# A change to a kernel

A Trainium2 kernel in raw Bass. Each change is traced through the code before it is run; then its result is given, and at the end why.

## The inputs

From the reference program:

~~~python
kernel_name = 'mk_xattn_ffn_d1_seqx_r2_7a18c0'
~~~

The reference program's inputs, by name, type and shape:

~~~text
x: float32 [16, 512, 512]
ctx_1024: float32 [16, 77, 512]
mask_Bx1xSxS2_ik0: int32 [16, 1, 512, 77]
L0_xattn_w_q: float32 [512, 512]
L0_xattn_b_q: float32 [512]
L0_xattn_w_k: float32 [512, 512]
L0_xattn_b_k: float32 [512]
L0_xattn_w_v: float32 [512, 512]
L0_xattn_b_v: float32 [512]
L0_xattn_w_out: float32 [512, 512]
L0_xattn_b_out: float32 [512]
L0_ffn_ln_gamma: float32 [512]
L0_ffn_ln_beta: float32 [512]
L0_ffn_fc1_q: int32 [512, 2048]
L0_ffn_fc1_scales: float32 [4, 2048]
L0_ffn_fc1_bias: float32 [2048]
L0_ffn_fc2_q: int32 [2048, 512]
L0_ffn_fc2_scales: float32 [16, 512]
L0_ffn_fc2_bias: float32 [512]
~~~

## The kernel

This version passes the check below. Parts that the changes do not touch are left out, as marked.

~~~python
from contextlib import ExitStack
import concourse.bass as bass
from concourse import mybir
F32 = mybir.dt.float32
F32R = mybir.dt.float32r
I32 = mybir.dt.int32
# ... lines 7 to 12 stand in the diff
BATCH, SEQ, DM = 16, 512, 512
KEYS = 77
HEADS, DK = 16, 32
FF = 2048
EPS = 1e-5
ZERO_POINT = 128.0
# ... lines 19 to 21 left out
KT = DM // P
HG = P // DK
GK = HG * KEYS
NF = FF // P
CUTS = (0, 103, 206, GK)
CTX = BATCH * KEYS
CHUNK_B = 4
CHUNK = CHUNK_B * KEYS
LAST = BATCH - 1
# ... lines 31 to 39 left out
def wait(eng, sem, value):
    if isinstance(value, int) and value <= 0:
        return
    eng.wait_ge(sem, value)
def by_parity(b, par):
    return b - par if par else b
def one(ap, b):
    return ap[b:b + 1] if isinstance(b, int) else ap[bass.ds(b, 1)]
def keys_and_values(nc, outer, ctxT, wT, b_k, b_v, k_dram, v_dram, w_q, w_o, k_diag, v_diag):
    ROWS = [(r, min(P, CTX - r)) for r in range(0, CTX, P)]
    NR = len(ROWS)
    NC = BATCH // CHUNK_B
    with ExitStack() as ctx:
        def sb(name, shape, dt=F32):
            return ctx.enter_context(nc.sbuf_tensor(name, shape, dt))
        def sem(name):
            return ctx.enter_context(nc.semaphore(name))
# ... lines 57 to 66 left out
        bank = [ctx.enter_context(nc.psum_tensor(f"kv_bank{i}", [P, 512], F32)) for i in range(4)]
        split_to = [w_k, w_v, w_q, w_o]
        factor = [1.0, 1.0, SCALE, 1.0]
        w_in = [sem(f"w_in{i}") for i in range(4)]
        c_in = [sem(f"ctx_in{i}") for i in range(NC)]
        bias_in = sem("kv_bias_in")
        w_hi, w_lo = sem("kv_w_hi"), sem("kv_w_lo")
        c_hi, c_lo = sem("ctx_hi"), sem("ctx_lo")
        full = sem("kv_full")
        k_hi, k_lo = sem("k_hi"), sem("k_lo")
        v_sum, v_hi, v_lo = sem("v_sum"), sem("v_hi"), sem("v_lo")
        k_kept = [sem(f"k_kept{i}") for i in range(2)]
        v_kept = [sem(f"v_kept{i}") for i in range(2)]
        block = ctx.enter_context(nc.Block())
        NK = NC * KT
        @block.sync
        def _(sp):
# ... lines 84 to 95 left out
            for c in range(2, NC):
                sp.wait_ge(c_lo, c - 1)
# ... lines 98 to 101 left out
            for n in range(NK):
                c, g = n // KT, n % KT
                sp.wait_ge(k_lo, n + 1)
                for part in (HI, LO):
                    sp.dma_start(
                        k_dram[c * CHUNK_B:(c + 1) * CHUNK_B, :, part, g, :].rearrange("b p k -> p b k").bitcast(F32),
                        k_out[n % 2][:, part, :].rearrange("p (b k) -> p b k", k=KEYS).bitcast(F32),
# ... lines 109 to 122 left out
        def _(act):
            def hi_w(i):
                act.wait_ge(w_in[i], 16)
                nc.scalar.activation(split_to[i][:, HI, :, :], raw[i % 2][:, :, :], ACT.Copy,
                                     scale=factor[i]).then_inc(w_hi, 1)
            def hi_ctx(c):
                act.wait_ge(c_in[c], 16)
                nc.scalar.activation(ctx_s[:, HI, :, c * CHUNK:(c + 1) * CHUNK], ctx_raw[c % 2][:, :, :],
                                     ACT.Copy).then_inc(c_hi, 1)
# ... lines 132 to 147 left out
            for r, (row, rows) in enumerate(ROWS):
# ... lines 149 to 151 left out
                nc.scalar.activation(v_out[r % 2][0:rows, HI, :], v32[r % 2][0:rows, :], ACT.Copy).then_inc(v_hi, 1)
        @block.vector
        def _(dve):
            def lo_w(i):
                dve.wait_ge(w_hi, i + 1)
                nc.vector.scalar_tensor_tensor(
                    out=split_to[i][:, LO, :, :], in0=raw[i % 2][:, :, :], scalar=factor[i],
                    in1=split_to[i][:, HI, :, :].bitcast(F32), op0=ALU.mult, op1=ALU.subtract).then_inc(w_lo, 1)
            def lo_ctx(c):
                dve.wait_ge(c_hi, c + 1)
                cols = slice(c * CHUNK, (c + 1) * CHUNK)
                nc.vector.tensor_tensor(ctx_s[:, LO, :, cols], ctx_raw[c % 2][:, :, :],
                                        ctx_s[:, HI, :, cols].bitcast(F32), ALU.subtract).then_inc(c_lo, 1)
# ... lines 165 to 170 left out
            for n in range(NK):
                g = n % KT
                dve.wait_ge(k_hi, n + 1)
                nc.vector.scalar_tensor_tensor(
                    out=k_out[n % 2][:, LO, :], in0=bank[n % 4][:, 0:CHUNK], scalar=bk[:, g:g + 1],
                    in1=k_out[n % 2][:, HI, :].bitcast(F32), op0=ALU.add, op1=ALU.subtract).then_inc(k_lo, 1)
                if n in (4, 8):
                    lo_w(1 + n // 4)
            def lo_v(r):
                rows = ROWS[r][1]
                dve.wait_ge(v_hi, r + 1)
                nc.vector.tensor_tensor(v_out[r % 2][0:rows, LO, :], v32[r % 2][0:rows, :],
                                        v_out[r % 2][0:rows, HI, :].bitcast(F32), ALU.subtract).then_inc(v_lo, 1)
            for r, (row, rows) in enumerate(ROWS):
                dve.wait_ge(full, NK + r + 1)
                wait(dve, v_lo, r - 1)
                nc.vector.tensor_tensor(v32[r % 2][0:rows, :], bank[(NK + r) % 4][0:rows, :], bv[0:rows, :],
                                        ALU.add).then_inc(v_sum, 1)
# ... lines 189 to 192 left out
        def _(pe):
            for n in range(NK):
# ... lines 195 to 197 left out
                if g == 0:
                    pe.wait_ge(c_lo, c + 1)
                if n >= 4:
                    pe.wait_ge(k_lo, n - 3)
                for i, (s, m) in enumerate(PASSES):
                    for k in range(KT):
                        mm = nc.tensor.matmul(bank[n % 4][:, 0:CHUNK], w_k[:, s, k, g * P:(g + 1) * P],
                                              ctx_s[:, m, k, c * CHUNK:(c + 1) * CHUNK],
                                              start=(i == 0 and k == 0), stop=(i == 2 and k == KT - 1))
                mm.then_inc(full, 1)
            pe.wait_ge(w_lo, 2)
            for r, (row, rows) in enumerate(ROWS):
# ... lines 210 to 213 left out
                for i, (s, m) in enumerate(PASSES):
                    for k in range(KT):
                        mm = nc.tensor.matmul(bank[(NK + r) % 4][0:rows, :], ctx_s[:, s, k, row:row + rows],
                                              w_v[:, m, k, :],
                                              start=(i == 0 and k == 0), stop=(i == 2 and k == KT - 1))
                mm.then_inc(full, 1)
# ... lines 220 to 241 left out
def attention(nc, x, mask, b_q, b_o, ident_dram, k_dram, v_dram, x2_dram, w_q, w_o, k_diag, v_diag):
    with ExitStack() as ctx:
        def sb(name, shape, dt=F32):
            return ctx.enter_context(nc.sbuf_tensor(name, shape, dt))
        def sem(name):
            return ctx.enter_context(nc.semaphore(name))
# ... lines 248 to 271 left out
        score = ctx.enter_context(nc.psum_tensor("score", [P, TT, 512], F32))
        work = [ctx.enter_context(nc.psum_tensor(f"work{i}", [P, 512], F32)) for i in range(2)]
        tbank = [ctx.enter_context(nc.psum_tensor(f"tbank{i}", [P, 512], F32)) for i in range(2)]
        const_in = sem("const_in")
        x_in = sem("x_in")
        mask_in, k_in, v_in = ([sem(f"{n}{i}") for i in range(2)] for n in ("mask_in", "k_in", "v_in"))
        res_in = [sem(f"res_in{t}") for t in range(TT)]
        x2_out = [sem(f"x2_out{t}") for t in range(TT)]
        half_set, ln_own, var_done, rstd_done, ln_done, xn_done = (
            sem(n) for n in ("half_set", "ln_own", "var_done", "rstd_done", "ln_done", "xn_done"))
        bias_done, res_ready = sem("bias_done"), sem("res_ready")
        work_full, work_free = sem("work_full"), sem("work_free")
        t_full, t_hi, t_lo = sem("t_full"), sem("t_hi"), sem("t_lo")
        x_hi, q_hi, a_hi = sem("x_hi"), sem("q_hi"), sem("a_hi")
        score_full, masked, peaked, bq_done = (sem(n) for n in ("score_full", "masked", "peaked", "bq_done"))
        exp_done, totalled, inverted, normed = (sem(n) for n in ("exp_done", "totalled", "inverted", "normed"))
        block = ctx.enter_context(nc.Block())
        def run(eng, start, body, end):
            start()
            body(0, 0)
            body(1, 1)
            with eng.Fori(1, BATCH // 2 - 1) as pair:
                body(pair * 2, 0)
                body(pair * 2 + 1, 1)
            body(BATCH - 2, 0)
            body(LAST, 1)
            end()
        def exists(b):
            return not isinstance(b, int) or 0 <= b < BATCH
        @block.sync
        def _(sp):
# ... lines 303 to 342 left out
            def start():
                load_x(0)
                sp.dma_start(ident[:, :], ident_dram).then_inc(const_in, 16)
                sp.dma_start(bq_in[:, :], b_q).then_inc(const_in, 16)
                sp.dma_start(bo[:, :], b_o.partition_broadcast(P)).then_inc(const_in, 16)
                load_mask(0, 0)
                load_k(0, 0)
                load_x(1)
                load_k(1, 1)
                load_mask(1, 1)
                load_v(0, 0)
            def body(b, par):
                load_res(b - 1, 0)
                load_x(b + 2)
                load_res(b - 1, 1)
                load_res(b - 1, 2)
                load_k(b + 2, par)
                store_x2(b - 2, 3)
                load_v(b + 1, 1 - par)
                load_res(b - 1, 3)
                load_mask(b + 2, par)
                for t in range(3):
                    store_x2(b - 1, t)
            def end():
                store_x2(LAST - 1, 3)
                for t in range(TT):
                    load_res(LAST, t)
                for t in range(TT):
                    store_x2(LAST, t)
                for t in range(TT):
                    sp.wait_ge(x2_out[t], 16 * BATCH)
            run(sp, start, body, end)
        @block.gpsimd
        def _(pool):
# ... lines 377 to 383 left out
            def add_bo(b, t):
                if exists(b):
                    pool.wait_ge(res_in[t], b * 16 + 16)
                    nc.gpsimd.tensor_tensor(res[:, t, :], res[:, t, :], bo[:, :], ALU.add).then_inc(res_ready, 1)
# ... lines 388 to 393 left out
            def start():
                nc.gpsimd.memset(minus_half[:, :], -0.5).then_inc(half_set, 1)
                pool.wait_ge(half_set, 1)
                finish_ln(0)
                finish_ln(1)
                norm(0, 0)
                pool.wait_ge(const_in, 48)
            def body(b, par):
                norm(b, 1)
                add_bo(b - 1, 0)
                norm(b, 2)
                add_bo(b - 1, 1)
                norm(b, 3)
                finish_ln(b + 2)
                add_bo(b - 1, 2)
                norm(b + 1, 0)
                add_bo(b - 1, 3)
            def end():
                for t in range(TT):
                    add_bo(LAST, t)
            run(pool, start, body, end)
        @block.scalar
        def _(act):
# ... lines 417 to 422 left out
            def x_his(b, k):
                if exists(b):
# ... lines 425 to 427 left out
                    nc.scalar.activation(xT[:, HI, k, :], tbank[bank_of(f"A{k}", b)][:, :],
                                         ACT.Copy).then_inc(x_hi, 1)
# ... lines 430 to 435 left out
            def t_his(b, g, t):
# ... lines 437 to 443 left out
                nc.scalar.activation(pT[0:n, g % 2, HI, t, :], tbank[bank_of(f"T{g}{t}", b)][0:n, :],
                                     ACT.Copy).then_inc(t_hi, 1)
            def exps(b, g, t):
                if exists(b):
                    if t == 0:
                        act.wait_ge(peaked, b * KT + (g + 1))
# ... lines 450 to 455 left out
            def a_his(b, par, g):
                if exists(b):
# ... lines 458 to 460 left out
                    nc.scalar.activation(aT[:, par, HI, g, :], work[bank_of(f"V{g}", b)][:, :],
                                         ACT.Copy).then_inc(a_hi, 1)
            def start():
                make_xn(0, range(TT))
                for k in range(KT):
                    x_his(0, k)
                act.wait_ge(bq_done, 1)
                for g in range(KT):
                    q_his(0, g)
                make_xn(1, range(TT))
                for t in range(TT):
                    exps(0, 0, t)
                for k in range(KT):
                    x_his(1, k)
                for t in range(TT):
                    exps(0, 1, t)
            def body(b, par):
                for g in range(KT):
                    eb, eg = (b, g + 2) if g < 2 else (b + 1, g - 2)
                    t_his(b, g, 0)
                    t_his(b, g, 1)
                    exps(eb, eg, 0)
                    exps(eb, eg, 1)
                    t_his(b, g, 2)
                    exps(eb, eg, 2)
                    q_his(b + 1, g)
                    if g == 2:
                        make_xn(b + 2, (0, 1))
                    exps(eb, eg, 3)
                    if g == 2:
                        make_xn(b + 2, (2, 3))
                    if g == 3:
                        for k in range(KT):
                            x_his(b + 2, k)
                    if g == 0:
                        a_his(b - 1, 1 - par, 3)
                    else:
                        a_his(b, par, g - 1)
            def end():
                a_his(LAST, 1, 3)
            run(act, start, body, end)
        @block.vector
        def _(dve):
# ... lines 504 to 510 left out
            def layernorm(b):
                if exists(b):
# ... lines 513 to 517 left out
                    nc.vector.tensor_scalar(var_eps[:, :], mv[:, :, 1], EPS, None, ALU.add).then_inc(var_done, 1)
# ... lines 519 to 524 left out
            def x_los(b, k):
                if exists(b):
                    dve.wait_ge(x_hi, b * KT + (k + 1))
                    nc.vector.tensor_tensor(xT[:, LO, k, :], tbank[bank_of(f"A{k}", b)][:, :],
                                            xT[:, HI, k, :].bitcast(F32), ALU.subtract).then_inc(t_lo, 1)
            def q_los(b, g):
                if exists(b):
                    dve.wait_ge(q_hi, b * KT + (g + 1))
                    nc.vector.scalar_tensor_tensor(
                        out=qT[:, g % 2, LO, :], in0=work[bank_of(f"Q{g}", b)][:, :], scalar=bq[:, g:g + 1],
                        in1=qT[:, g % 2, HI, :].bitcast(F32), op0=ALU.add, op1=ALU.subtract).then_inc(work_free, 1)
            def t_los(b, g, t):
                n = CUTS[t + 1] - CUTS[t]
                dve.wait_ge(t_hi, (b * KT + g) * 3 + (t + 1))
                nc.vector.tensor_tensor(pT[0:n, g % 2, LO, t, :], tbank[bank_of(f"T{g}{t}", b)][0:n, :],
                                        pT[0:n, g % 2, HI, t, :].bitcast(F32), ALU.subtract).then_inc(t_lo, 1)
            def a_los(b, par, g):
                if exists(b):
                    dve.wait_ge(a_hi, b * KT + (g + 1))
                    nc.vector.tensor_tensor(aT[:, par, LO, g, :], work[bank_of(f"V{g}", b)][:, :],
                                            aT[:, par, HI, g, :].bitcast(F32), ALU.subtract).then_inc(work_free, 1)
            def mask_scores(b, par, g):
                if exists(b):
# ... lines 548 to 552 left out
                    nc.vector.tensor_tensor(
# ... lines 554 to 556 left out
                        ALU.add).then_inc(masked, 1)
            def by_head(g):
                return prob[:, g, :, :].rearrange("p t (h k) -> p (t h) k", k=KEYS)
            def peaks(b, g):
                if exists(b):
                    dve.wait_ge(masked, b * KT + (g + 1))
                    nc.vector.tensor_reduce(neg_peak[:, g, :], by_head(g), AX.X, ALU.max,
                                            negate=True).then_inc(peaked, 1)
            def totals(b, g):
                if exists(b):
                    dve.wait_ge(exp_done, b * KT + (g + 1))
                    nc.vector.tensor_reduce(total[:, g, :], by_head(g), AX.X, ALU.add).then_inc(totalled, 1)
                    dve.wait_ge(totalled, b * KT + (g + 1))
                    nc.vector.reciprocal(inv[:, g, :], total[:, g, :]).then_inc(inverted, 1)
            def project(b, t):
                if exists(b):
                    dve.wait_ge(work_full, ordinal(f"O{t}", b) + 1)
                    dve.wait_ge(res_ready, b * TT + (t + 1))
                    nc.vector.tensor_tensor(res[:, t, :], work[bank_of(f"O{t}", b)][:, :], res[:, t, :],
                                            ALU.add).then_inc(work_free, 1)
            def start():
                nc.vector.memset(carrier[:, 0:1], 0.0)
                token_stats(0, range(TT))
                layernorm(0)
                dve.wait_ge(const_in, 48)
                nc.vector.tensor_scalar(bq[:, :], bq_in[:, :], SCALE, None, ALU.mult).then_inc(bq_done, 1)
                make_bias(0, 0)
                for k in range(KT):
                    x_los(0, k)
                dve.wait_ge(bq_done, 1)
                q_los(0, 0)
                q_los(0, 1)
                mask_scores(0, 0, 0)
                q_los(0, 2)
                peaks(0, 0)
                mask_scores(0, 0, 1)
                q_los(0, 3)
                token_stats(1, range(TT))
                layernorm(1)
                peaks(0, 1)
                mask_scores(0, 0, 2)
                peaks(0, 2)
                for k in range(KT):
                    x_los(1, k)
                totals(0, 0)
                totals(0, 1)
            def body(b, par):
                for g in range(KT):
                    t_los(b, g, 0)
                    t_los(b, g, 1)
                    if g == 0:
                        mask_scores(b, par, 3)
                    else:
                        mask_scores(b + 1, 1 - par, g - 1)
                    t_los(b, g, 2)
                    if g == 0:
                        peaks(b, 3)
                    else:
                        peaks(b + 1, g - 1)
                    q_los(b + 1, g)
                    if g == 3:
                        x_los(b + 2, 0)
                        x_los(b + 2, 1)
                    if g == 0:
                        project(b - 2, 3)
                        make_bias(b + 1, 1 - par)
                        token_stats(b + 2, (0, 1))
                        totals(b, 2)
                        a_los(b - 1, 1 - par, 3)
                    else:
                        project(b - 1, g - 1)
                        if g == 1:
                            token_stats(b + 2, (2, 3))
                            totals(b, 3)
                            layernorm(b + 2)
                        else:
                            totals(b + 1, g - 2)
                        if g == 3:
                            x_los(b + 2, 2)
                            x_los(b + 2, 3)
                        a_los(b, par, g - 1)
            def end():
                project(LAST - 1, 3)
                a_los(LAST, 1, 3)
                for t in range(TT):
                    project(LAST, t)
            run(dve, start, body, end)
        @block.tensor
        def _(pe):
# ... lines 646 to 651 left out
            def transpose_x(b, k):
                if exists(b):
# ... lines 654 to 656 left out
                    for t in range(TT):
                        mm = nc.tensor.transpose(to[:, t * P:(t + 1) * P], x_sb[:, t, k * P:(k + 1) * P],
                                                 ident[:, :])
                    mm.then_inc(t_full, 1)
            def queries(b, g):
                if exists(b):
# ... lines 663 to 665 left out
                    for i, (s, m) in enumerate(PASSES):
                        for k in range(KT):
                            mm = nc.tensor.matmul(to[:, :], w_q[:, s, k, g * P:(g + 1) * P], xT[:, m, k, :],
                                                  start=(i == 0 and k == 0), stop=(i == 2 and k == KT - 1))
                    mm.then_inc(work_full, 1)
            def scores(b, par, g):
                if exists(b):
# ... lines 673 to 676 left out
                    for t in range(TT):
                        for i, (s, m) in enumerate(PASSES):
                            mm = nc.tensor.matmul(score[:, t, 0:GK], qT[:, g % 2, s, t * P:(t + 1) * P],
                                                  k_diag[:, par, m * KT + g, :], start=(i == 0), stop=(i == 2))
                    mm.then_inc(score_full, 1)
            def transpose_p(b, g, t):
# ... lines 683 to 685 left out
                for tt in range(TT):
                    mm = nc.tensor.transpose(to[0:CUTS[t + 1] - CUTS[t], tt * P:(tt + 1) * P],
                                             prob[:, g, tt, CUTS[t]:CUTS[t + 1]], ident[:, :])
                mm.then_inc(t_full, 1)
            def weigh_values(b, par, g):
                if exists(b):
# ... lines 692 to 695 left out
                    for t in range(3):
                        n = CUTS[t + 1] - CUTS[t]
                        for i, (s, m) in enumerate(PASSES):
                            mm = nc.tensor.matmul(to[:, :], v_diag[0:n, par, t, s * KT + g, :],
                                                  pT[0:n, g % 2, m, t, :],
                                                  start=(t == 0 and i == 0), stop=(t == 2 and i == 2))
                    mm.then_inc(work_full, 1)
            def project(b, par, t):
                if exists(b):
# ... lines 705 to 707 left out
                    for i, (s, m) in enumerate(PASSES):
                        for g in range(KT):
                            mm = nc.tensor.matmul(to[:, :], aT[:, par, s, g, t * P:(t + 1) * P], w_o[:, m, g, :],
                                                  start=(i == 0 and g == 0), stop=(i == 2 and g == KT - 1))
                    mm.then_inc(work_full, 1)
            def start():
                pe.wait_ge(const_in, 48)
                for k in range(KT):
                    transpose_x(0, k)
                queries(0, 0)
                queries(0, 1)
                scores(0, 0, 0)
                queries(0, 2)
                scores(0, 0, 1)
                queries(0, 3)
                scores(0, 0, 2)
                for k in range(KT):
                    transpose_x(1, k)
            def body(b, par):
                for g in range(KT):
                    transpose_p(b, g, 0)
                    transpose_p(b, g, 1)
                    if g == 0:
                        scores(b, par, 3)
                    else:
                        scores(b + 1, 1 - par, g - 1)
                    transpose_p(b, g, 2)
                    queries(b + 1, g)
                    if g == 0:
                        project(b - 2, par, 3)
                        weigh_values(b - 1, 1 - par, 3)
                    else:
                        if g == 3:
                            transpose_x(b + 2, 0)
                            transpose_x(b + 2, 1)
                        project(b - 1, 1 - par, g - 1)
                        if g == 3:
                            transpose_x(b + 2, 2)
                            transpose_x(b + 2, 3)
                        weigh_values(b, par, g - 1)
            def end():
                project(LAST - 1, 0, 3)
                weigh_values(LAST, 1, 3)
                for t in range(TT):
                    project(LAST, 1, t)
            run(pe, start, body, end)
def feed_forward(nc, x2_dram, out, ident_dram, gamma, beta, q1, s1, b1, q2, s2, b2):
    with ExitStack() as ctx:
        def sb(name, shape, dt=F32):
            return ctx.enter_context(nc.sbuf_tensor(name, shape, dt))
        def sem(name):
# ... lines 759 to 770 stand in the diff
        b1_col = sb("b1_col", [P, NF])
        b2_half = sb("b2_half", [P, DM])
        x2 = sb("x2", [P, 2, TT, DM])
        h = sb("h", [P, TT, DM])
        h_f = sb("h_f", [P, 2, SEQ])
        stats, mv = sb("stats3", [P, TT, 6]), sb("mv3", [P, TT, 2])
# ... lines 777 to 779 left out
        h_scale, h_shift = rstds[:, 1, :], sb("h_shift", [P, TT])
        u_scale, u_shift = sb("u_scale", [P, TT]), sb("u_shift", [P, TT])
        y = sb("y", [P, 2, SEQ])
        th = sb("th", [P, 2, SEQ])
        a = sb("a", [P, 2, 2, SEQ], F32R)
        acc = ctx.enter_context(nc.psum_tensor("acc", [P, TT, 512], F32))
# ... lines 786 to 792 stand in the diff
            sem(n) for n in ("half_set3", "ln_own3", "var_done3", "rstd_done3", "ln_done3"))
        h_done, r_done, res_done = sem("h_done"), sem("r_done"), sem("res_done")
        h_full, h_scaled, h_hi, h_lo = sem("h_full"), sem("h_scaled"), sem("h_hi"), sem("h_lo")
        g_full, y_begun, added, th_done, a_done, a_hi, a_lo = (
            sem(n) for n in ("g_full", "y_begun", "added", "th_done", "a_done", "a_hi3", "a_lo3"))
        f2_done, acc_full, out_ready = sem("f2_done"), sem("acc_full"), sem("out_ready")
        block = ctx.enter_context(nc.Block())
        AHEAD = 2
# ... lines 801 to 803 left out
        NEXT_H = {10: 0, 11: 1, 12: 2, 13: 3}
        NEXT_RES = {12: (0, 1), 13: (2, 3)}
        H_EARLY = (0, 1)
        def run(eng, start, body, end):
            start()
            body(0, 0)
            body(1, 1)
            with eng.Fori(1, BATCH // 2 - 1) as pair:
                body(pair * 2, 0)
                body(pair * 2 + 1, 1)
            body(BATCH - 2, 0)
            body(LAST, 1)
            end()
        def exists(b):
            return not isinstance(b, int) or 0 <= b < BATCH
        def first(b):
            return isinstance(b, int) and b == 0
        def back(b, f, steps):
            return (b, f - steps) if f >= steps else (b - 1, f - steps + NF)
        @block.sync
        def _(sp):
# ... lines 825 to 836 left out
            def load_w(f):
                if f >= LOADS:
                    sp.wait_ge(w2_lo, f - LOADS + 1)
                cols = slice(f * P, (f + 1) * P)
                sp.dma_start(w1_codes[:, :, cols], q1.rearrange("(k p) n -> p k n", p=P)[:, :, cols]
                             ).then_inc(w_in[f % LOADS], 16)
                sp.dma_start(w2_codes[:, LO, f, :], q2[cols, :]).then_inc(w_in[f % LOADS], 16)
                sp.dma_start(w2_f[:, HI, f, :], s2[f, :].partition_broadcast(P)).then_inc(w_in[f % LOADS], 16)
            def start():
                load_x2(0, 0)
                load_w(0)
                for to, of in ((ident, ident_dram), (gam, gamma), (bet, beta), (b1_col, b1)):
                    sp.dma_start(to[:, :], of).then_inc(const_in, 16)
                sp.dma_start(s1_col[:, :, :], s1).then_inc(const_in, 16)
                load_w(1)
                sp.dma_start(b2_half[:, :], b2.partition_broadcast(P)).then_inc(const_in, 16)
                load_w(2)
                load_x2(1, 1)
                for f in range(3, NF):
                    load_w(f)
            def body(b, par):
                if not first(b):
                    store(b - 1, 1 - par)
                    load_x2(b + 1, 1 - par)
            def end():
                store(LAST, 1)
                for i in range(2):
                    sp.wait_ge(out_kept[i], 8 * TT * BATCH)
            run(sp, start, body, end)
        @block.gpsimd
        def _(pool):
            def residual(b, par):
                if exists(b):
                    for t in range(TT):
                        pool.wait_ge(r_done, b * TT + (t + 1))
                        nc.gpsimd.tensor_tensor(x2[:, par, t, :], x2[:, par, t, :], b2_half[:, :],
                                                ALU.add).then_inc(res_done, 1)
            def finish_ln(b):
                if exists(b):
# ... lines 876 to 878 left out
                                            ALU.pow).then_inc(rstd_done, 1)
                    pool.wait_ge(rstd_done, b + 1)
                    nc.gpsimd.tensor_tensor(h_shift[:, :], neg_mean[:, :], h_scale, ALU.mult).then_inc(ln_done, 1)
                    nc.gpsimd.tensor_tensor(u_shift[:, :], neg_mean[:, :], rstds[:, 0, :], ALU.mult).then_inc(ln_done, 1)
                    nc.gpsimd.tensor_scalar(u_scale[:, :], rstds[:, 0, :], 1.0, None, ALU.add).then_inc(ln_done, 1)
# ... lines 884 to 898 stand in the diff
            def start():
                nc.gpsimd.memset(minus_half[:, :, :], -0.5).then_inc(half_set, 1)
# ... lines 901 to 922 stand in the diff
            def make_h(b, par, tiles):
                if exists(b):
                    if tiles[0] == 0:
                        act.wait_ge(ln_done, b * 3 + 3)
                        if exists(b - 1):
                            act.wait_ge(h_full, b * KT)
                    for t in tiles:
                        nc.scalar.activation(h[:, t, :], x2[:, par, t, :], ACT.Identity,
                                             scale=rstds[:, 1, t:t + 1], bias=h_shift[:, t:t + 1]).then_inc(h_done, 1)
            def make_r(b, par, tiles):
                if exists(b):
                    for t in tiles:
# ... lines 935 to 937 left out
            def h_his(b, par, k):
                if exists(b):
                    act.wait_ge(h_full, b * KT + (k + 1))
                    wait(act, h_lo, b * KT + (k - 1))
                    nc.scalar.activation(h_f[:, k % 2, :], g_bank[k][:, :], ACT.Identity,
                                         scale=gam[:, k:k + 1], bias=bet[:, k:k + 1]).then_inc(h_scaled, 1)
                    act.wait_ge(h_scaled, b * KT + (k + 1))
                    if k == 0 and exists(b - 2):
# ... lines 946 to 951 stand in the diff
            def begin(b, f):
                n = b * NF + f
                act.wait_ge(g_full, n * KT + 1)
                wait(act, a_lo, n - 1)
                nc.scalar.activation(y[:, f % 2, :], g_bank[0][:, :], ACT.Identity, scale=s1_col[:, 0, f:f + 1],
                                     bias=b1_col[:, f:f + 1]).then_inc(y_begun, 1)
            def tanh(b, f):
                if exists(b):
                    act.wait_ge(added, (b * NF + (f + 1)) * ADDS)
                    nc.scalar.activation(th[:, f % 2, :], y[:, f % 2, :], ACT.Tanh, scale=0.5).then_inc(th_done, 1)
            def a_his(b, f):
                if exists(b):
                    n = b * NF + f
                    act.wait_ge(a_done, n + 1)
                    wait(act, f2_done, n - 1)
                    nc.scalar.activation(a[:, f % 2, HI, :], y[:, f % 2, :], ACT.Copy).then_inc(a_hi, 1)
            def start():
                act.wait_ge(const_in, 96)
                make_h(0, 0, range(TT))
                split_w(0)
                for k in range(KT):
                    h_his(0, 0, k)
                split_w(1)
                make_r(0, 0, range(TT))
            def body(b, par):
                for f in range(NF):
                    if f - 1 in NEXT_H and NEXT_H[f - 1] not in H_EARLY:
                        h_his(b + 1, 1 - par, NEXT_H[f - 1])
                    begin(b, f)
                    tanh(*back(b, f, 1))
                    a_his(*back(b, f, 1))
                    if f in NEXT_H and NEXT_H[f] in H_EARLY:
                        h_his(b + 1, 1 - par, NEXT_H[f])
                    if first(b) and f + AHEAD < NF:
                        split_w(f + AHEAD)
                    if f in NEXT_ROWS:
                        make_h(b + 1, 1 - par, NEXT_ROWS[f])
                    if f in NEXT_RES:
                        make_r(b + 1, 1 - par, NEXT_RES[f])
            def end():
                tanh(LAST, NF - 1)
                a_his(LAST, NF - 1)
            run(act, start, body, end)
        @block.vector
        def _(dve):
            def token_stats(b, par, tiles):
                if exists(b):
                    if tiles[0] == 0:
                        dve.wait_ge(x2_in[par], by_parity(b, par) * 8 + 16)
                        wait(dve, ln_done, b * 3)
                    for t in tiles:
                        nc.vector.bn_stats(stats[:, t, :], x2[:, par, t, :]).then_inc(own, 1)
            def layernorms(b):
                if exists(b):
# ... lines 1006 to 1011 left out
                    nc.vector.tensor_scalar(var_eps[:, 0, :], var, EPS, None, ALU.add).then_inc(var_done, 1)
                    nc.vector.tensor_scalar(var_eps[:, 1, :], var, 1.0 + EPS, EPS * EPS,
                                            ALU.mult, ALU.add).then_inc(var_done, 1)
                    nc.vector.tensor_scalar(neg_mean[:, :], mean, -1.0, None, ALU.mult).then_inc(var_done, 1)
            def split_w(f):
                dve.wait_ge(w2_hi, f + 1)
# ... lines 1018 to 1023 stand in the diff
                if k == 1:
                    dve.wait_ge(y_begun, n + 1)
                else:
                    dve.wait_ge(added, n * ADDS + (k - 1))
                nc.vector.scalar_tensor_tensor(out=y[:, f % 2, :], in0=g_bank[k][:, :], scalar=s1_col[:, k, f:f + 1],
                                               in1=y[:, f % 2, :], op0=ALU.mult, op1=ALU.add).then_inc(added, 1)
            def activate(b, f):
                if exists(b):
                    dve.wait_ge(th_done, b * NF + (f + 1))
                    nc.vector.scalar_tensor_tensor(out=y[:, f % 2, :], in0=th[:, f % 2, :], scalar=1.0,
                                                   in1=y[:, f % 2, :], op0=ALU.add, op1=ALU.mult).then_inc(a_done, 1)
            def a_los(b, f):
                if exists(b):
                    dve.wait_ge(a_hi, b * NF + (f + 1))
                    nc.vector.tensor_tensor(a[:, f % 2, LO, :], y[:, f % 2, :], a[:, f % 2, HI, :].bitcast(F32),
                                            ALU.subtract).then_inc(a_lo, 1)
            def outputs(b, par, tiles):
                if exists(b):
                    for t in tiles:
                        if t < TT - 1:
                            dve.wait_ge(acc_full, b * (TT - 1) + (t + 1))
                        else:
                            dve.wait_ge(f2_done, b * NF + NF)
                        dve.wait_ge(res_done, b * TT + (t + 1))
                        nc.vector.tensor_tensor(x2[:, par, t, :], acc[:, t, :], x2[:, par, t, :],
                                                ALU.add).then_inc(out_ready, 1)
            def start():
                nc.vector.memset(carrier[:, 0:1], 0.0)
                dve.wait_ge(const_in, 96)
# ... lines 1053 to 1060 stand in the diff
                        outputs(b - 1, 1 - par, (2,))
                    add_group(b, f, 1)
                    if f == 2:
                        outputs(b - 1, 1 - par, (3,))
                    activate(*back(b, f, 1))
                    add_group(b, f, 2)
                    if f == 1:
                        outputs(b - 1, 1 - par, (0,))
                    a_los(*back(b, f, 1))
                    if f == 1:
# ... lines 1071 to 1077 stand in the diff
                        layernorms(b + 1)
            def end():
                activate(LAST, NF - 1)
                a_los(LAST, NF - 1)
                outputs(LAST, 1, range(TT))
            run(dve, start, body, end)
        @block.tensor
        def _(pe):
            def transpose_h(b, k):
                if exists(b):
                    if k == 0:
                        pe.wait_ge(h_done, b * TT + TT)
                    for t in range(TT):
                        mm = nc.tensor.transpose(g_bank[k][:, t * P:(t + 1) * P], h[:, t, k * P:(k + 1) * P],
                                                 ident[:, :])
                    mm.then_inc(h_full, 1)
            def group_used(b, f, k):
                if k == 0:
# ... lines 1096 to 1114 stand in the diff
                n = b * NF + f
                pe.wait_ge(a_lo, n + 1)
                if first(b):
                    pe.wait_ge(w2_lo, f + 1)
                for t in range(TT):
                    if f == 0 and exists(b - 1):
                        pe.wait_ge(out_ready, b * TT + (t - 3))
                    for i, (s, m) in enumerate(PASSES):
                        mm = nc.tensor.matmul(acc[:, t, :], a[:, f % 2, s, t * P:(t + 1) * P], w2[:, m, f, :],
                                              start=(f == 0 and i == 0), stop=(f == NF - 1 and i == 2))
                    if f == NF - 1 and t < TT - 1:
                        mm.then_inc(acc_full, 1)
                mm.then_inc(f2_done, 1)
            def next_h(b, f):
                if exists(b + 1):
                    group_used(b, f, NEXT_H[f])
                    transpose_h(b + 1, NEXT_H[f])
            def start():
# ... lines 1133 to 1150 stand in the diff
    v_dram = nc.dram_tensor("v_kept_dram", (CTX, 2 * DM), F32R, kind="Internal").ap()
    x2_dram = nc.dram_tensor("x2_kept_dram", (BATCH, SEQ, DM), F32, kind="Internal").ap()
    with ExitStack() as ctx:
        w_q = ctx.enter_context(nc.sbuf_tensor("w_q", [P, 2, KT, DM], F32R))
        w_o = ctx.enter_context(nc.sbuf_tensor("w_o", [P, 2, KT, DM], F32R))
        k_diag = ctx.enter_context(nc.sbuf_tensor("k_diag", [P, 2, 2 * KT, GK], F32R))
        v_diag = ctx.enter_context(nc.sbuf_tensor("v_diag", [P, 2, 3, 2 * KT, P], F32R))
# ... lines 1158 to 1160 left out
def kernel(x, ctx_1024, mask_Bx1xSxS2_ik0, L0_xattn_w_q, L0_xattn_b_q, L0_xattn_w_k, L0_xattn_b_k, L0_xattn_w_v,
# ... lines 1162 to 1168 left out
    arrays = {
        "x": x,
        "ctxT": np.asarray(ctx_1024).reshape(CTX, DM).T,
        "mask": np.asarray(mask_Bx1xSxS2_ik0).reshape(BATCH, SEQ, KEYS),
# ... lines 1173 to 1184 left out
        "fc1_scales": np.asarray(L0_ffn_fc1_scales).reshape(KT, NF, P).transpose(2, 0, 1),
# ... lines 1186 to 1196 left out
    out = nc.dram_tensor("out_x", (BATCH, SEQ, DM), F32, kind="ExternalOutput").ap()
    xattn_ffn(nc, *args, out)
    return run_bass_kernel_spmd(nc, [given], core_ids=[0]).results[0]["out_x"]
~~~

## The check

Each version is built for the chip and then run in the instruction-level simulator with its race detector on. The run must end, and the outputs must be finite and agree with the reference within bounds. A version can fail by a data race, a semaphore race, a deadlock, NaN or inf, wrong values, a read of memory that it has not written, or a refusal by the build. The simulator fills memory that was never written with NaN and refuses most reads of bytes that still belong to an earlier tile.

## Change 1, to the kernel above

~~~diff
--- before.py
+++ after.py
@@ -7,6 +7,7 @@
 ALU = mybir.AluOpType
 ACT = mybir.ActivationFunctionType
 AX = mybir.AxisListType
+RMAX = bass.bass_isa.ReduceOp.max
 P = 128
 HI, LO = 0, 1
 PASSES = ((HI, HI), (HI, LO), (LO, HI))
@@ -759,12 +760,17 @@
             return ctx.enter_context(nc.semaphore(name))
         ident = sb("ident3", [P, P])
         w1_at = nc.sbuf_base
-        w1 = sb("w1", [P, KT, FF], F32R)
+        w1_lo = sb("w1_lo", [P, KT, FF], F32R)
         w1_codes = nc.alloc_sbuf_tensor_at("w1_codes", [P, KT, FF], I32, offset=w1_at)
+        w1_f = nc.alloc_sbuf_tensor_at("w1_f", [P, KT, FF], F32, offset=w1_at)
         w2_at = nc.sbuf_base
         w2 = sb("w2", [P, 2, NF, DM], F32R)
         w2_codes = nc.alloc_sbuf_tensor_at("w2_codes", [P, 2, NF, DM], I32, offset=w2_at)
         w2_f = nc.alloc_sbuf_tensor_at("w2_f", [P, 2, NF, DM], F32, offset=w2_at)
+        w1_hi = sb("w1_hi", [P, KT, FF], F32R)
+        lo_peak = sb("lo_peak", [P, NF * KT])
+        row_peak, any_peak = sb("row_peak", [P, 1]), sb("any_peak", [P, 1])
+        lo_used = sb("lo_used", [P, 1], I32)
         hT = [sb(f"hT{i}", [P, 2, KT, SEQ], F32R) for i in range(2)]
         gam, bet = sb("gamma_col", [P, KT]), sb("beta_col", [P, KT])
         s1_col = sb("s1_col", [P, KT, NF])
@@ -786,7 +792,10 @@
         g_bank = [ctx.enter_context(nc.psum_tensor(f"g_bank{k}", [P, 512], F32)) for k in range(KT)]
         const_in, b2_done = sem("const_in3"), sem("b2_done")
         w_in = [sem(f"w_in3_{i}") for i in range(LOADS)]
-        w1_done, q_f, w_f, w2_hi, w2_lo = (sem(n) for n in ("w1_done", "q_f", "w_f", "w2_hi", "w2_lo"))
+        c_f, q_f, w_f, w2_hi, w2_lo = (sem(n) for n in ("c_f", "q_f", "w_f", "w2_hi", "w2_lo"))
+        c_hi, c_lo, peaked, all_peaked, lo_known = (
+            sem(n) for n in ("c_hi", "c_lo", "lo_peaked", "lo_all_peaked", "lo_known"))
+        any_peaked = sem("lo_any_peaked")
         x2_in = [sem(f"x2_in{i}") for i in range(2)]
         out_kept = [sem(f"out_kept{i}") for i in range(2)]
         half_set, own, var_done, rstd_done, ln_done = (
@@ -884,15 +893,20 @@
             def dequantise(f):
                 cols = slice(f * P, (f + 1) * P)
                 pool.wait_ge(w_in[f % LOADS], 48 * (f // LOADS + 1))
-                nc.gpsimd.tensor_scalar(w1[:, :, cols], w1_codes[:, :, cols], -ZERO_POINT, None,
-                                        ALU.add).then_inc(w1_done, 1)
+                nc.gpsimd.tensor_scalar(w1_f[:, :, cols], w1_codes[:, :, cols], -ZERO_POINT, None,
+                                        ALU.add).then_inc(c_f, 1)
                 w = w2_f[:, LO, f, :]
                 nc.gpsimd.tensor_scalar(w, w2_codes[:, LO, f, :], -ZERO_POINT, None, ALU.add).then_inc(q_f, 1)
                 pool.wait_ge(q_f, f + 1)
                 nc.gpsimd.tensor_tensor(w, w, w2_f[:, HI, f, :], ALU.mult).then_inc(w_f, 1)
-            def h_los(b, par):
-                if exists(b):
-                    for k in range(KT):
+            def code_lo(f):
+                cols = slice(f * P, (f + 1) * P)
+                pool.wait_ge(c_hi, f + 1)
+                nc.gpsimd.tensor_tensor(w1_lo[:, :, cols], w1_f[:, :, cols], w1_hi[:, :, cols].bitcast(F32),
+                                        ALU.subtract).then_inc(c_lo, 1)
+            def h_los(b, par, tiles):
+                if exists(b):
+                    for k in tiles:
                         pool.wait_ge(h_hi, b * KT + (k + 1))
                         nc.gpsimd.tensor_tensor(hT[par][:, LO, k, :], h_f[:, k % 2, :],
                                                 hT[par][:, HI, k, :].bitcast(F32), ALU.subtract).then_inc(h_lo, 1)
@@ -901,22 +915,30 @@
                 pool.wait_ge(half_set, 1)
                 finish_ln(0)
                 dequantise(0)
-                h_los(0, 0)
+                code_lo(0)
+                h_los(0, 0, range(KT))
                 dequantise(1)
+                code_lo(1)
                 pool.wait_ge(b2_done, 1)
             def body(b, par):
                 if first(b):
-                    for f in range(AHEAD, 2 * AHEAD):
+                    for f in range(AHEAD, NF):
                         dequantise(f)
-                    residual(0, 0)
-                    for f in range(2 * AHEAD, NF):
-                        dequantise(f)
+                        code_lo(f)
+                        if f == 2 * AHEAD:
+                            residual(0, 0)
                         if f == AHEAD + min(NEXT_ROWS):
                             finish_ln(1)
+                        if f - AHEAD in NEXT_H and NEXT_H[f - AHEAD] in H_EARLY:
+                            h_los(1, 1, (NEXT_H[f - AHEAD],))
+                    h_los(1, 1, [k for k in range(KT) if k not in H_EARLY])
                 else:
                     finish_ln(b + 1)
-                h_los(b + 1, 1 - par)
+                    h_los(b + 1, 1 - par, range(KT))
                 residual(b + 1, 1 - par)
+                if first(b):
+                    pool.wait_ge(all_peaked, 1)
+                    nc.gpsimd.partition_all_reduce(any_peak[:, :], row_peak[:, :], P, RMAX).then_inc(any_peaked, 1)
             run(pool, start, body, lambda: None)
         @block.scalar
         def _(act):
@@ -946,6 +968,9 @@
                         act.wait_ge(g_full, (b - 1) * (NF * KT))
                     nc.scalar.activation(hT[par][:, HI, k, :], h_f[:, k % 2, :], ACT.Copy).then_inc(h_hi, 1)
             def split_w(f):
+                act.wait_ge(c_f, f + 1)
+                cols = slice(f * P, (f + 1) * P)
+                nc.scalar.activation(w1_hi[:, :, cols], w1_f[:, :, cols], ACT.Copy).then_inc(c_hi, 1)
                 act.wait_ge(w_f, f + 1)
                 nc.scalar.activation(w2[:, HI, f, :], w2_f[:, LO, f, :], ACT.Copy,
                                      scale=0.25).then_inc(w2_hi, 1)
@@ -1018,6 +1043,17 @@
                 nc.vector.scalar_tensor_tensor(out=w2[:, LO, f, :], in0=w2_f[:, LO, f, :], scalar=0.25,
                                                in1=w2[:, HI, f, :].bitcast(F32),
                                                op0=ALU.mult, op1=ALU.subtract).then_inc(w2_lo, 1)
+            def peak_of_lo(f):
+                dve.wait_ge(c_lo, f + 1)
+                nc.vector.tensor_reduce(lo_peak[:, f * KT:(f + 1) * KT],
+                                        w1_lo[:, :, f * P:(f + 1) * P].bitcast(F32), AX.X, ALU.max,
+                                        apply_absolute_value=True).then_inc(peaked, 1)
+            def gather_peaks():
+                dve.wait_ge(peaked, NF)
+                nc.vector.tensor_reduce(row_peak[:, :], lo_peak[:, :], AX.X, ALU.max).then_inc(all_peaked, 1)
+            def know_lo():
+                dve.wait_ge(any_peaked, 1)
+                nc.vector.tensor_scalar(lo_used[:, :], any_peak[:, :], 0.0, None, ALU.not_equal).then_inc(lo_known, 1)
             def add_group(b, f, k):
                 n = b * NF + f
                 dve.wait_ge(g_full, n * KT + (k + 1))
@@ -1053,8 +1089,9 @@
                 token_stats(0, 0, range(TT))
                 layernorms(0)
                 nc.vector.tensor_scalar(b2_half[:, :], b2_half[:, :], 0.5, None, ALU.mult).then_inc(b2_done, 1)
-                split_w(0)
-                split_w(1)
+                for f in range(AHEAD):
+                    split_w(f)
+                    peak_of_lo(f)
             def body(b, par):
                 for f in range(NF):
                     if f == 2:
@@ -1071,7 +1108,12 @@
                         outputs(b - 1, 1 - par, (1,))
                     if first(b) and f + AHEAD < NF:
                         split_w(f + AHEAD)
+                        peak_of_lo(f + AHEAD)
                     add_group(b, f, 3)
+                    if first(b) and f == NF - AHEAD:
+                        gather_peaks()
+                    if first(b) and f == NF - 1:
+                        know_lo()
                     if f in NEXT_STATS:
                         token_stats(b + 1, 1 - par, (NEXT_STATS[f],))
                     if f == max(NEXT_STATS):
@@ -1096,19 +1138,22 @@
                     wait(pe, y_begun, b * NF + (f + 1))
                 else:
                     wait(pe, added, (b * NF + f) * ADDS + k)
-            def fc1(b, par, f):
+            def fc1(b, par, f, lo):
                 if f == 0:
                     pe.wait_ge(h_lo, b * KT + KT)
                 if first(b):
-                    pe.wait_ge(w1_done, f + 1)
+                    pe.wait_ge(c_lo, f + 1)
+                cols = slice(f * P, (f + 1) * P)
                 for k in range(KT):
                     group_used(*back(b, f, 1), k)
                     if f and NEXT_H.get(f - 1) == k and exists(b + 1):
                         pe.wait_ge(h_scaled, (b + 1) * KT + (k + 1))
-                    for part in (HI, LO):
-                        mm = nc.tensor.matmul(g_bank[k][:, :], w1[:, k, f * P:(f + 1) * P], hT[par][:, part, k, :],
-                                              start=(part == HI), stop=(part == LO))
-                    mm.then_inc(g_full, 1)
+                    nc.tensor.matmul(g_bank[k][:, :], w1_hi[:, k, cols], hT[par][:, HI, k, :], start=True, stop=False)
+                    if lo:
+                        nc.tensor.matmul(g_bank[k][:, :], w1_lo[:, k, cols], hT[par][:, HI, k, :],
+                                         start=False, stop=False)
+                    nc.tensor.matmul(g_bank[k][:, :], w1_hi[:, k, cols], hT[par][:, LO, k, :],
+                                     start=False, stop=True).then_inc(g_full, 1)
             def fc2(b, f):
                 if not exists(b):
                     return
@@ -1133,18 +1178,31 @@
                 pe.wait_ge(const_in, 96)
                 for k in range(KT):
                     transpose_h(0, k)
-            def body(b, par):
+            def body(b, par, lo):
                 for f in range(NF):
-                    fc1(b, par, f)
+                    fc1(b, par, f, lo)
                     if f in NEXT_H and NEXT_H[f] in H_EARLY:
                         next_h(b, f)
                     fc2(*back(b, f, 2))
                     if f in NEXT_H and NEXT_H[f] not in H_EARLY:
                         next_h(b, f)
-            def end():
+            def others(lo):
+                body(1, 1, lo)
+                with pe.Fori(1, BATCH // 2 - 1) as pair:
+                    body(pair * 2, 0, lo)
+                    body(pair * 2 + 1, 1, lo)
+                body(BATCH - 2, 0, lo)
+                body(LAST, 1, lo)
                 fc2(LAST, NF - 2)
                 fc2(LAST, NF - 1)
-            run(pe, start, body, end)
+            start()
+            body(0, 0, True)
+            pe.wait_ge(lo_known, 1)
+            used = pe.value_load(lo_used[0:1, 0:1], min_val=0, max_val=1)
+            with pe.If(used != 0):
+                others(True)
+            with pe.Else():
+                others(False)
 def xattn_ffn(nc, x, ctxT, mask, wqT, b_q, wkT, b_k, wvT, b_v, woT, b_o, ident, gamma, beta, q1, s1, b1, q2, s2, b2,
               out):
     k_dram = nc.dram_tensor("k_kept_dram", (BATCH, P, 2, KT, KEYS), F32R, kind="Internal").ap()
~~~

### Trace

**Step 1, inventory in diff order.**
- `RMAX` names a reduce op.
- SBUF: `w1` becomes `w1_lo`, with `w1_f` as an F32 view at `w1_at`. New tensors are `w1_hi`, `lo_peak`, `row_peak`, `any_peak`, `lo_used`.
- Semaphores: `w1_done` goes; `c_f, c_hi, c_lo, peaked, all_peaked, lo_known, any_peaked` arrive.
- Pool: `dequantise` writes `w1_f`; new `code_lo`; `h_los` takes tiles; `start` and `body` are reordered; a cross-partition reduce ends body 0.
- ACT: `split_w` first writes `w1_hi`.
- DVE: `peak_of_lo`, `gather_peaks`, `know_lo`.
- PE: `fc1` takes `lo` and uses up to three matmuls; bodies 1 to 15 sit in an If/Else on `lo_used`.

**Step 2, space.** Bytes per partition: ident 512, `w1_lo` 32768, `w2` 65536, `w1_hi` 32768, peaks and flag 256+12, `hT` 2×16384, gamma and beta 32, `s1_col` 256, `b1_col` 64, `b2_half` 2048, `x2` 16384, `h` 8192, `h_f` 4096, `stats` and `mv` 128, `h_shift/u_scale/u_shift` 48, `y` 4096, `th` 4096, `a` 8192. The sum is 212252. The Trainium skill's SBUF page gives about 208 KiB usable on trn2, leaving about 600. Lines 777 to 779 are left out; the visible uses (`var_eps`, `rstds`, `minus_half`, `neg_mean`) need about 112, and `carrier`'s size is unseen. Padding of small tensors would cost perhaps 200 more. The printed part fits narrowly; the exact total cannot be formed.

**Step 3, aliasing of codes, `w1_f`, `w1_lo`.** Could `w1_lo` overwrite `w1_f` before ACT has read it? `code_lo` has `pool.wait_ge(c_hi, f + 1)`, and that increment is on ACT's read of `w1_f`, which itself waited `c_f >= f+1`. The subtraction is elementwise over identical addresses on one engine. Its own earlier write is ordered through the `c_f` then `c_hi` chain. `w1_codes` are read in `dequantise` after `w_in`. No second load touches the same columns.

**Step 4, readers of the weights.** `fc1` in body 0 waits `c_lo >= f+1`, which follows `c_hi >= f+1`, so both halves exist. Later bodies wait on neither, but PE has already met `c_lo >= 16` at f = 15. `peak_of_lo` also waits `c_lo`, and only reads beside PE.

**Step 5, start trips.** Pool: `finish_ln(0)`, `dequantise(0)`, then `code_lo(0)` needs `c_hi` 1. ACT reaches `split_w(0)` after `make_h(0,…)`, which needs `ln_done` 3, already issued. ACT then runs `h_his(0,0,k)`; k = 2 waits `h_lo >= 1`, supplied by `h_los(0,0,…)` after `code_lo(0)`. `dequantise(1)` follows, and `split_w(1)` on ACT meets it. DVE issues the `b2_done` multiply before its split loop, so Pool's last start wait is met.

**Step 6, middle trips of body 0.** At f on ACT, `split_w(f+2)` comes after `begin(0,f)` and the previous activation. DVE waits in `peak_of_lo(f+2)` before `add_group(0,f,3)`. Does ACT need that group first? `begin(0,f)` needs group 0 and `a_lo >= n-1`; `tanh` needs f-1 only. No cycle. `residual(0,0)` at Pool f = 4 waits `r_done` up to 4, made in ACT start. `finish_ln(1)` stays after the same `dequantise`; the extra `code_lo` there needs ACT's `split_w(min(NEXT_ROWS)+2)`, issued before `make_h` of that trip. DVE's peak needs no later piece than its existing `split_w` did.

**Step 7, the interleaved `h_los`.** Would Pool and ACT block each other?
- ACT f = 10: `h_his(1,1,0)`, then `split_w(12)` (`c_hi` 13). Pool f = 12: `code_lo(12)`, then `h_los` k = 0 on `h_hi` 5.
- ACT f = 11: `h_his(1,1,1)` waits `h_lo >= 4`, held from batch 0; `c_hi` 14 follows. Pool f = 13: k = 1, `h_lo` 6.
- ACT f = 12: `c_hi` 15. Pool `code_lo(14)` runs.
- ACT f = 13: `h_his(1,1,2)` waits `h_lo >= 5`, present, and `h_full` 7 from `next_h(0,12)`, which needs `added >= 38`, done in DVE trip 12. Then `c_hi` 16; Pool `code_lo(15)`.
- ACT f = 14: `h_his(1,1,3)` waits `h_lo >= 6`, present. Pool then does tiles 2 and 3.

PE at `fc1(0,13)`, k = 2 waits `h_scaled` 7, from ACT trip 13 before its `begin`. The loop remains open.

**Step 8, the flag.** DVE trip 13 gives `peaked` 16; trip 14 runs `gather_peaks`. Pool ends with `h_los`, `residual(1,1)` (`r_done` 8 from ACT trips 12 and 13), then waits `all_peaked`. DVE trip 15 waits `any_peaked` after `add_group(0,15,3)`. Pool's needs reach ACT trip 14 and DVE trip 14, not DVE trip 15. PE finishes `fc2(0,13)` before waiting `lo_known`, so nothing is owed in return.

**Step 9, operands.** The per-tile reduce takes [P,4,128] to [P,4], and the gather takes [P,64] to [P,1]; both are SBUF on DVE. The cross-partition maximum is on GpSimd, which the Trainium skill's GPSIMD page assigns to that engine. No Pool operand is in PSUM. `lo_used` is int32, written as 0 or 1 and loaded from partition 0 after `lo_known`. `pe.If`/`pe.Else` forms are builder behaviour not printed.

**Step 10, values.** Eight-bit codes less 128 are small integers, so the rounded high half should be exact and the remainder 0; the Else branch drops a zero term. If not zero, the flag keeps it. Accumulation opens with `start=True` and closes on the `w1_hi` × LO matmul, whose `g_full` increment is on the last matmul. Queue order makes that cover all of them. Counts stay four per f in both branches.

**Step 11, tail of PE.** `others` runs bodies 1, Fori 1 to 6, 14, 15 and the last two `fc2`, matching the removed `run`. `fc2(0,14)` and `fc2(0,15)` fall in body 1 with their `w2_lo` waits.

**Step 12, forecast.** No fault was followed to a failure. The riskiest access is `code_lo`'s in-place write, closed by `pool.wait_ge(c_hi, f + 1)`. Remaining doubt lies in the narrow space margin and the branch's build. A pass is expected.

Verdict before the run: it passes the check (chance of passing: 77 in 100).

### Result

The version passed the check.

## Why change 1 passed

A near version deadlocked:

~~~text
DeadlockException: Deadlock detected!
simulate(): machine quiescent with 34 timeline(s) still parked — deadlock:
  core 0 I-5176: parked on SemWait { wait: SyncWait { sync_type: semaphore, id: 205, ant_name: Some("out_ready"), wait_mode: sem_ge_imm, wait_value: Some(1), wait_reg: None }, receive_overhead_ns: 0 }
  core 0 I-5457: parked on SemWait { wait: SyncWait { sync_type: semaphore, id: 174, ant_name: Some("c_hi"), wait_mode: sem_ge_imm, wait_value: Some(16), wait_reg: None }, receive_overhead_ns: 35 }
[cut]
~~~

From that version to this one:

~~~diff
--- before.py
+++ after.py
@@ -905,7 +905,7 @@
                 nc.gpsimd.tensor_tensor(w1_lo[:, :, cols], w1_f[:, :, cols], w1_hi[:, :, cols].bitcast(F32),
                                         ALU.subtract).then_inc(c_lo, 1)
-            def h_los(b, par):
-                if exists(b):
-                    for k in range(KT):
+            def h_los(b, par, tiles):
+                if exists(b):
+                    for k in tiles:
                         pool.wait_ge(h_hi, b * KT + (k + 1))
                         nc.gpsimd.tensor_tensor(hT[par][:, LO, k, :], h_f[:, k % 2, :],
@@ -917,5 +917,5 @@
                 dequantise(0)
                 code_lo(0)
-                h_los(0, 0)
+                h_los(0, 0, range(KT))
                 dequantise(1)
                 code_lo(1)
@@ -930,7 +930,10 @@
                         if f == AHEAD + min(NEXT_ROWS):
                             finish_ln(1)
+                        if f - AHEAD in NEXT_H and NEXT_H[f - AHEAD] in H_EARLY:
+                            h_los(1, 1, (NEXT_H[f - AHEAD],))
+                    h_los(1, 1, [k for k in range(KT) if k not in H_EARLY])
                 else:
                     finish_ln(b + 1)
-                h_los(b + 1, 1 - par)
+                    h_los(b + 1, 1 - par, range(KT))
                 residual(b + 1, 1 - par)
                 if first(b):
~~~

The weakest place is batch 0. Pool splits code pieces while ACT both produces `c_hi` and writes the next batch's `h_f`, which has two slots. In trip 13 ACT runs `h_his(1,1,2)` before `split_w(15)`. Its `wait(act, h_lo, b * KT + (k - 1))` is `h_lo >= 5`, the subtraction of tile 0 for batch 1.

Here Pool issues that subtraction in time: `if f - AHEAD in NEXT_H and NEXT_H[f - AHEAD] in H_EARLY:` runs tile 0 after `code_lo(12)` and tile 1 after `code_lo(13)`. `h_lo` thus reaches 5 and 6 before `code_lo(15)` waits `c_hi >= 16`. The early tiles need only `h_hi` 5 and 6, from ACT trips 10 and 11.

In the near version the whole `h_los(b + 1, 1 - par)` stood after the loop. Pool then waited for `c_hi` 16, ACT for `h_lo` 5, and each increment lay behind the other wait. The message shows one side: I-5457 is parked on `c_hi`, value 16. The wait on `out_ready`, value 1, is likely only downstream, and the ACT wait is not in the uncut part. The deciding rule comes from the code: each engine issues its own stream in order, so crossed waits cannot be met.

On a chip. No chip run of this version is shown, and a pass in the simulator leaves that open.

The trace in hindsight. Step 7 decided it: "`h_his(1,1,2)` waits `h_lo >= 5`, present" is exactly the edge that the near version lacked, and its counts recompute (`c_hi` 13 to 16, `h_full` 7, `added` 38, `h_scaled` 7).

Step 6's "DVE's peak needs no later piece than its existing `split_w` did" holds for the piece number, which is f for both, but it leaves out one more Pool instruction. `peak_of_lo` waits `c_lo`, which needs Pool's `code_lo(f)`; `split_w` needs `w2_hi`, whose Pool source `dequantise(f)` is issued earlier. The extra need still makes no cycle.

Step 2's sum of 212252 is right, but its 112 bytes and `carrier` rested on left-out lines. Step 6 also leaned on the unseen `NEXT_ROWS`. The result settles that the space fits and the branch builds. Which branch ran is not shown.

To carry over. When a wait on another engine is added inside a producer loop, check whether that engine, before the awaited increment, needs something this engine issues only after the loop, and run the last trips with their semaphore values.
